# A change to a kernel

A Trainium2 kernel in raw Bass. Each change is traced through the code before it is run; then its result is given, and at the end why.

## The inputs

From the reference program:

~~~python
kernel_name = 'mk_conv_preact_d2_conv_nchw128_485cb5'
~~~

The reference program's inputs, by name, type and shape:

~~~text
x: float32 [16, 128, 128, 128]
L0_conv_w_in: float32 [256, 128]
L0_conv_b_in: float32 [256]
L0_conv_kg_w1: float32 [256, 256]
L0_conv_kg_b1: float32 [256]
L0_conv_kg_w2: float32 [2304, 256]
L0_conv_kg_b2: float32 [2304]
L0_conv_w_out: float32 [128, 256]
L0_conv_b_out: float32 [128]
L1_conv_freq_mask: float32 [1, 128, 1, 1]
L1_conv_amp_w: float32 [128, 128]
L1_conv_amp_b: float32 [128]
L1_conv_phase_w: float32 [128, 128]
L1_conv_phase_b: float32 [128]
~~~

## The kernel

This version passes the check below. Parts that the changes do not touch are left out, as marked.

~~~python
import concourse.bass as bass
from concourse import mybir
from contextlib import ExitStack
F32 = mybir.dt.float32
F16 = mybir.dt.float16
ALU = mybir.AluOpType
ACT = mybir.ActivationFunctionType
B, C, H, W = 16, 128, 128, 128
HID = 2 * C
TAPS = 9
ROWS = 8
SP = ROWS * W
TP = SP // 2
STRIPS = H // ROWS
N = B * STRIPS
PW = W + 2
RING = 32
XS_SLOTS = 23
LAG1 = 19
SIDE = 56
EXTRA = 2
NB = TAPS - 1 - EXTRA
CW = W - SIDE
STATS = (B - 1) * STRIPS
GROUP = 4
EPS = 1e-5
def conv_preact_kernel(nc, x, w_in_t, b_in, w1_t, b1, w2_t, b2, w_out_t, b_out, mask, amp_w, amp_b,
                       ph_w, ph_b, cos_m, sin_m, group_m, ident_m, valid_m, out):
    ctx = ExitStack()
    with ctx:
        def sb(name, shape, dt=F32):
            return ctx.enter_context(nc.sbuf_tensor(name, shape, dt))
        def pb(name, shape):
            return ctx.enter_context(nc.psum_tensor(name, shape, F32))
        def sem(name):
            return ctx.enter_context(nc.semaphore(name))
        vectors = sb("vectors", [C, 304])
        taken = [0]
        def few(n):
            taken[0] += n
            return vectors[:, taken[0] - n:taken[0]]
        X = sb("X", [C, XS_SLOTS * SP])
        XS = sb("XS", [C, SP])
        hi = sb("hi", [C, RING, W], F16)
        lo = sb("lo", [C, RING, W], F16)
        xh = sb("xh", [C, RING + 2, PW])
        side = sb("side", [C, RING + 2, SIDE + 2])
        tsum = sb("tsum", [C, SP])
        tprod = sb("tprod", [C, SP])
        wm = sb("wm", [C, 2, 2, SP])
        zt = sb("zt", [C, 2, TP])
        w2p = sb("w2p", [C, 2, 2, TAPS, HID], F16)
        w1t = sb("w1t", [C, 2, HID])
        wint = sb("wint", [C, HID])
        wn = sb("wn", [C, HID])
        woutt = sb("woutt", [C, 2, C])
        ident = sb("ident", [C, C])
        groupm = sb("groupm", [C, C])
        lt = sb("lt", [C, C])
        lpt = sb("lpt", [C, 2, C])
        valid = sb("valid", [64, 6, CW], F16)
        wa = sb("wa", [C, 2, 2, TAPS * C], F16)
        wtmp = sb("wtmp", [C, 3 * C])
        wb = sb("wb", [C, 2, 2, HID], F16)
        vb = sb("vb", [64, 2, C], F16)
        bx = sb("bx", [C, 64])
        bh = sb("bh", [C, TAPS], F16)
        hv = sb("hv", [C, 2, 4], F16)
        bk = few(TAPS)
        zero = few(1)
        binp = few(2)
        b1p = few(2)
        b2p = few(2 * TAPS)
        boutp = few(1)
        cl = few(1)
        lb = few(2)
        beta = few(2)
        bp = [few(2), few(2)]
        kk = [few(2 * TAPS), few(2 * TAPS)]
        sumx, sqx = few(STRIPS), few(STRIPS)
        sum1, sq1 = few(4 * STRIPS), few(STRIPS)
        pooled = few(2)
        pm = few(4)
        hcx = few(2)
        kraw = few(4 * TAPS)
        spent = few(3 * STRIPS)
        st = {}
        for who in ("x", "1"):
            st[who] = {k: few(n) for k, n in
                       (("agg", 2), ("gm", 2), ("t", 1), ("v", 1), ("ln", 1), ("r0", 1), ("r", 1), ("mm", 2))}
        bnx = wm[:, 0, 0, 0:12 * STRIPS].rearrange("p (t s) -> p t s", s=6)
        w2t = X[:, STRIPS * SP:STRIPS * SP + 2 * TAPS * HID].rearrange("p (k t o) -> p k t o", k=2, t=TAPS)
        cosm, sinm, ampw, phw = (wm[:, 1, 0, i * C:(i + 1) * C] for i in range(4))
        m1 = wm[:, 1, 0, 4 * C:6 * C]
        small = wm[:, 1, 0, 6 * C:6 * C + 4]
        maskp, ampb, phb, nphb = (small[:, i:i + 1] for i in range(4))
        psA = pb("psA", [C, 2, TP])
        accB = pb("accB", [C, SP])
        psBO = pb("psBO", [C, 2, TP])
        psB, psO = psBO[:, 0, :], psBO[:, 1, :]
        accS = pb("accS", [C, TP])
        psL = pb("psL", [C, TP])
        s_const = sem("s_const")
        s_xin = [sem(f"s_xin{j}") for j in range(4)]
        s_first = [sem(f"s_first{n}") for n in range(STRIPS)]
        s_sin = sem("s_sin")
        s_out = [sem(f"s_out{j}") for j in range(4)]
        s_zero = sem("s_zero")
        s_valid = sem("s_valid")
        s_hi = sem("s_hi")
        s_lo = sem("s_lo")
        s_xm = sem("s_xm")
        s_xe = sem("s_xe")
        s_cv = sem("s_cv")
        s_tap = sem("s_tap")
        s_st = sem("s_st")
        s_t0 = sem("s_t0")
        s_t1 = sem("s_t1")
        s_ta = sem("s_ta")
        s_ks0 = sem("s_ks0")
        s_wa = sem("s_wa")
        s_wB = sem("s_wB")
        s_wS = sem("s_wS")
        s_om = sem("s_om")
        s_x1 = sem("s_x1")
        s_lm = sem("s_lm")
        s_re = sem("s_re")
        s_add = sem("s_add")
        s_b0 = sem("s_b0")
        s_sx = sem("s_sx")
        s_bx = sem("s_bx")
        s_b1 = sem("s_b1")
        hk = {}
        for who in ("x", "1"):
            for k in ("agg", "mom", "gps", "gsb", "var", "ln", "r0", "r", "pool"):
                hk[who + k] = sem(f"s_{who}_{k}")
        s_wn = sem("s_wn")
        s_pps = sem("s_pps")
        s_psb = sem("s_psb")
        s_pl = sem("s_pl")
        s_hps = sem("s_hps")
        s_hcx = sem("s_hcx")
        s_hvh = sem("s_hvh")
        s_hvl = sem("s_hvl")
        s_ks = sem("s_ks")
        s_w2in = [sem(f"s_w2in{k}") for k in range(2)]
        s_w2h = sem("s_w2h")
        s_w2l = sem("s_w2l")
        s_kps = sem("s_kps")
        s_ksb = sem("s_ksb")
        s_kk = sem("s_kk")
        s_bxr = sem("s_bxr")
        s_bst = sem("s_bst")
        s_beta = sem("s_beta")
        s_tps = sem("s_tps")
        s_vst = sem("s_vst")
        s_kbc = sem("s_kbc")
        s_wt = sem("s_wt")
        s_wsh = sem("s_wsh")
        s_wsl = sem("s_wsl")
        s_wbh = sem("s_wbh")
        s_wbl = sem("s_wbl")
        s_lps = sem("s_lps")
        s_lpt = sem("s_lpt")
        s_lb = sem("s_lb")
        s_i = sem("s_i")
        s_j = sem("s_j")
        s_chain = {who: sem(f"s_chain_{who}") for who in ("x", "1")}
        s_fin = sem("s_fin")
        s_fre = sem("s_fre")
        consts = [
            (cosm, cos_m), (sinm, sin_m), (ampw, amp_w), (phw, ph_w), (maskp, mask), (ampb, amp_b),
            (phb, ph_b), (groupm[:], group_m), (ident[:], ident_m), (valid[:], valid_m), (wint[:], w_in_t),
            (binp[:], b_in), (b1p[:], b1), (b2p[:], b2), (boutp[:], b_out), (w1t[:], w1_t),
            (woutt[:], w_out_t),
        ]
        block = ctx.enter_context(nc.Block())
        def strip(n):
            return X[:, n % XS_SLOTS * SP:(n % XS_SLOTS + 1) * SP]
        def half(n, t):
            return strip(n)[:, t * TP:(t + 1) * TP]
        def rows_of(ap):
            return ap.rearrange("p (r c) -> p r c", c=W)
        def conv_out(t):
            return psA[:, t, 0:4 * CW].rearrange("p (r c) -> p r c", c=CW)
        def conv_mish(n, t):
            return rows_of(wm[:, n % 2, 0, t * TP:(t + 1) * TP])[:, :, SIDE:W]
        def side_out():
            return accS[:, 0:ROWS * SIDE].rearrange("p (r c) -> p r c", c=SIDE)
        def stat_strips(n):
            if n < 5:
                return (2 * n, 2 * n + 1)
            return (n + 5,) if n + 5 < STATS else ()
        def small_bank(t):
            return psA[:, t, :]
        def early_bank(n, t):
            return ((psB, psO), (psL[:], psA[:, 1, :]))[n][t]
        def early_side(n):
            return (accS[:, 0:ROWS * (SIDE + 1)], accB[:, 0:ROWS * (SIDE + 1)])[n]
        def final_pair(s):
            return (accB[:], psA[:].rearrange("p t c -> p (t c)"), psBO[:].rearrange("p t c -> p (t c)"))[s % 3]
        def final_z(s):
            return wm[:, s // 2 % 2, s % 2, :]
        @block.sync
        def _(eng):
            def load_x(n):
                b, s = n // STRIPS, n % STRIPS
                if n >= XS_SLOTS:
                    m = n - XS_SLOTS
                    eng.wait_ge(s_out[m % 4], 16 * (m // 4 + 1))
                else:
                    eng.wait_ge(s_w2l, 2)
                eng.dma_start(strip(n), x[b, :, s * SP:(s + 1) * SP]).then_inc(s_xin[n % 4], 16)
            def load_stat(c):
                if c > 0:
                    eng.wait_ge(s_sx, c)
                    eng.wait_ge(s_bx, c)
                b, s = 1 + c // STRIPS, c % STRIPS
                eng.dma_start(XS[:], x[b, :, s * SP:(s + 1) * SP]).then_inc(s_sin, 16)
            def store(m):
                b, s = m // STRIPS, m % STRIPS
                eng.wait_ge(s_add, 2 * m + 2)
                eng.dma_start(out[b, :, s * SP:(s + 1) * SP], strip(m)).then_inc(s_out[m % 4], 16)
            for n in range(STRIPS):
                eng.dma_start(strip(n), x[0, :, n * SP:(n + 1) * SP]).then_inc(s_first[n], 16)
                if n == 1:
                    for dst, src in consts:
# ... lines 228 to 236 left out
                for c in stat_strips(n):
                    if c + 1 < STATS:
                        load_stat(c + 1)
            for m in range(N - LAG1 - 1, N - STRIPS):
                store(m)
            for s in range(STRIPS):
                m = N - STRIPS + s
                eng.wait_ge(s_fin, s + 1)
                eng.dma_start(out[B - 1, :, s * SP:(s + 1) * SP], strip(m)).then_inc(s_out[m % 4], 16)
            for j in range(4):
                eng.wait_ge(s_out[j], 16 * (N // 4))
                eng.wait_ge(s_xin[j], 16 * (N - STRIPS) // 4)
            eng.wait_ge(s_sin, 16 * STATS)
        @block.scalar
        def _(eng):
            act = nc.scalar.activation
            def moments(who, i):
                sums, squares = ((sumx, sqx) if who == "x" else
                                 (sum1[:, i % 2 * 2 * STRIPS:(i % 2 + 1) * 2 * STRIPS], sq1))
                agg = st[who]["agg"]
                eng.wait_ge(s_bx if who == "x" else s_b1, STRIPS * (i if who == "x" else i + 1))
                if i > (who == "x"):
                    eng.wait_ge(hk[who + "pool"], i)
                act(spent[:, 0:sums.shape[1]], sums[:], ACT.Copy, scale=1.0 / (H * W), accum_out=agg[:, 0:1])
                act(spent[:, 2 * STRIPS:3 * STRIPS], squares[:], ACT.Copy, scale=1.0 / (H * W),
                    accum_out=agg[:, 1:2]).then_inc(hk[who + "mom"], 1)
                eng.wait_ge(hk[who + "mom"], i + 1)
            def stats_group(who, i, ps):
                eng.wait_ge(hk[who + "gps"], i + 1)
                act(st[who]["gm"][:], ps[:, 0:2], ACT.Copy).then_inc(hk[who + "gsb"], 1)
            def stats_rstd(who, i):
                d = st[who]
                eng.wait_ge(hk[who + "var"], i + 1)
                act(d["ln"][:], d["v"][:], ACT.Ln).then_inc(hk[who + "ln"], 1)
                eng.wait_ge(hk[who + "ln"], i + 1)
                act(d["r0"][:], d["ln"][:], ACT.Exp, scale=-0.5).then_inc(hk[who + "r0"], 1)
            def pooled_out(i, ps):
                eng.wait_ge(s_pps, i + 1)
                act(pm[:], ps[:, 0:4], ACT.Copy).then_inc(s_psb, 1)
            def hidden_out(i, ps):
                eng.wait_ge(s_hps, i + 1)
                act(hcx[:, 0:1], ps[:, 0:1], ACT.Relu, bias=b1p[:, 0:1])
                act(hcx[:, 1:2], ps[:, 1:2], ACT.Relu, bias=b1p[:, 1:2]).then_inc(s_hcx, 1)
                eng.wait_ge(s_hcx, i + 1)
                act(hv[:, :, 1], hcx[:], ACT.Copy).then_inc(s_hvh, 1)
            def kernels_out(i, ps):
                eng.wait_ge(s_kps, i + 1)
                act(kraw[:], ps[:, 0:4 * TAPS], ACT.Copy).then_inc(s_ksb, 1)
            def bias_out(i, ps):
                eng.wait_ge(s_tps, i + 1)
                act(vb[:, i % 2, :], ps[0:64, 0:C], ACT.Copy).then_inc(s_vst, 1)
                act(spent[:, 0:TAPS], bk[:], ACT.Copy, accum_out=beta[:, i % 2:i % 2 + 1]).then_inc(s_beta, 1)
                eng.wait_ge(s_beta, i + 1)
            def taps_high(i, u):
                eng.wait_ge(s_wt, 3 * i + u + 1)
                act(wa[:, i % 2, 0, 3 * u * C:3 * (u + 1) * C], wtmp[:], ACT.Copy).then_inc(s_wsh, 1)
            def weights_high(i):
                eng.wait_ge(s_wn, i + 1)
                act(wb[:, i % 2, 0, :], wn[:], ACT.Copy).then_inc(s_wbh, 1)
            def layer1_bias(i, ps):
                eng.wait_ge(s_lps, i + 1)
                act(lb[:, i % 2:i % 2 + 1], ps[:, 0:1], ACT.Identity, bias=cl[:, 0:1], scale=-1.0).then_inc(s_lb, 1)
            def edge_row(ring, n, src, bias):
                s, j, pw = n % STRIPS, n % 4, ring.shape[2]
                if s == 0:
                    act(ring[:, 0, :], zero.broadcast_to([C, pw]), ACT.Copy)
                elif s == STRIPS - 1:
                    act(ring[:, RING + 1, :], zero.broadcast_to([C, pw]), ACT.Copy)
                elif j == 0 or j == 3:
                    dst = ring[:, RING + 1 if j == 0 else 0, 1:(1 + W if pw == PW else pw)]
                    act(dst, src, ACT.Identity, bias=bias)
            def cast(n):
                if n < STRIPS:
                    eng.wait_ge(s_first[n], 16)
                else:
                    eng.wait_ge(s_xin[n % 4], 16 * (n // 4 - 3))
                if n >= 3:
                    eng.wait_ge(s_cv, 2 * (n - 3) + 1)
                if n >= 4:
                    eng.wait_ge(s_xm, 3 * (n - 4) + 3)
                j = n % 4
                act(hi[:, 8 * j:8 * j + 8, :], rows_of(strip(n)), ACT.Copy).then_inc(s_hi, 1)
            def evacuate(n, t, bank=None):
                eng.wait_ge(s_xm, 3 * n + t + 1)
                i, j = n // STRIPS, n % 4
                if t == 0:
                    if n >= 3:
                        eng.wait_ge(s_tap, NB * (n - 2))
                    if n % STRIPS == 0:
                        eng.wait_ge(s_pl, i + 1)
                ps = rows_of(psB if bank is None else bank)
                b1 = bp[i % 2][:, 1:2]
                if (j == 0 and t == 0) or (j == 3 and t == 1):
                    edge_row(xh, n, ps[:, t * 3, :], bias=b1)
                r0 = 8 * j + 4 * t + 1
                act(xh[:, r0:r0 + 4, 1:1 + W], ps, ACT.Identity, bias=b1).then_inc(s_xe, 1)
            def evacuate_side(n, at=None):
                eng.wait_ge(s_xm, 3 * n + 3)
                if n >= 3:
                    eng.wait_ge(s_st, 8 * (n - 2))
                i, j = n // STRIPS, n % 4
                ps = (psB[:, 0:ROWS * (SIDE + 1)] if at is None else at).rearrange("p (r c) -> p r c", c=SIDE + 1)
                b0 = bp[i % 2][:, 0:1]
                edge_row(side, n, ps[:, 0 if j == 0 else ROWS - 1, :], bias=b0)
                act(side[:, 8 * j + 1:8 * j + 9, 1:2 + SIDE], ps, ACT.Identity, bias=b0).then_inc(s_xe, 1)
            def tap_product(n, k):
                i, j = n // STRIPS, n % 4
                eng.wait_ge(s_xe, 3 * n + 2)
                eng.wait_ge(s_kk, i + 1)
                if k == 0:
                    if n >= 1:
                        eng.wait_ge(s_tap, NB * (n - 1) + 1)
                    dst, done = tsum, s_t0
                else:
                    if k >= 2:
                        eng.wait_ge(s_ta, EXTRA * n + k - 1)
                    elif n >= 3:
                        eng.wait_ge(s_b1, n - 2)
                    dst, done = tprod, s_t1
                act(rows_of(dst[:]), xh[:, 8 * j:8 * j + 8, k:k + W], ACT.Copy,
                    scale=kk[i % 2][:, TAPS + k:TAPS + k + 1]).then_inc(done, 1)
            def first_tap_side(n):
                i, j = n // STRIPS, n % 4
                eng.wait_ge(s_xe, min(3 * n + 6, 3 * N))
                eng.wait_ge(s_kk, i + 1)
                if n >= 1:
                    eng.wait_ge(s_wS, n)
                act(side_out(), side[:, 8 * j:8 * j + 8, 0:SIDE], ACT.Copy,
                    scale=kk[i % 2][:, 0:1]).then_inc(s_ks0, 1)
            def mish_conv(n, t):
                if n >= 2:
                    eng.wait_ge(s_om, 2 * (n - 2) + t + 1)
                eng.wait_ge(s_cv, 2 * n + t + 1)
                par = n // STRIPS % 2
                act(conv_mish(n, t), conv_out(t), ACT.Mish, bias=beta[:, par:par + 1]).then_inc(s_wa, 1)
            def mish_side(n):
                if n >= 2:
                    eng.wait_ge(s_om, 2 * (n - 1))
                eng.wait_ge(s_st, 8 * (n + 1))
                act(rows_of(wm[:, n % 2, 0, :])[:, :, 0:SIDE], side_out(), ACT.Mish).then_inc(s_wS, 1)
            def mish_taps(n):
                if n >= 2:
                    eng.wait_ge(s_om, 2 * (n - 1))
                eng.wait_ge(s_tap, NB * (n + 1))
                act(wm[:, n % 2, 1, :], accB[:], ACT.Mish).then_inc(s_wB, 1)
            def sum_x(c):
                eng.wait_ge(s_sin, 16 * (c + 1))
                if c >= 1:
                    eng.wait_ge(s_sx, c)
                    if c % STRIPS == 0:
                        eng.wait_ge(hk["xmom"], c // STRIPS + 1)
                act(XS[:], XS[:], ACT.Copy, accum_out=sumx[:, c % STRIPS:c % STRIPS + 1]).then_inc(s_sx, 1)
            def squares_x(c):
                eng.wait_ge(s_sx, c + 1)
                act(XS[:], XS[:], ACT.Square, accum_out=sqx[:, c % STRIPS:c % STRIPS + 1]).then_inc(s_bx, 1)
            def squares_1(n):
                s = n % STRIPS
                eng.wait_ge(s_x1, 2 * n + 2)
                eng.wait_ge(s_ta, EXTRA * min(n + 3, N))
                if n >= N - 2:
                    eng.wait_ge(s_b1, n)
                act(tprod[:], strip(n), ACT.Square, accum_out=sq1[:, s:s + 1]).then_inc(s_b1, 1)
            def relu(m, t):
                i = m // STRIPS
                if m % STRIPS + t == 0:
                    eng.wait_ge(s_lb, i + 1)
                eng.wait_ge(s_lm, 2 * m + t + 1)
                if m >= 1:
                    eng.wait_ge(s_add, 2 * m + t - 1)
                act(zt[:, t, :], psL[:], ACT.Relu, bias=lb[:, i % 2:i % 2 + 1]).then_inc(s_re, 1)
            nc.scalar.preload_act_table_set("mish")
            eng.wait_ge(s_const, 16 * len(consts))
            eng.wait_ge(s_i, 1)
            act(m1[:, 0:C], small_bank(0)[:, 0:C], ACT.Copy, scale=maskp)
            act(m1[:, C:2 * C], small_bank(0)[:, C:2 * C], ACT.Copy, scale=maskp)
            act(nphb, phb, ACT.Copy, scale=-1.0).then_inc(s_j, 1)
            eng.wait_ge(s_i, 2)
            act(lt[:], small_bank(0)[:, 0:C], ACT.Copy, scale=1.0 / C)
            act(cl[:], small_bank(0)[:, C:C + 1], ACT.Copy, scale=1.0 / C).then_inc(s_j, 1)
            eng.wait_ge(s_j, 2)
            eng.wait_ge(s_zero, 5)
            cast(0)
            cast(1)
            stats_group("x", 0, small_bank(0))
            stats_rstd("x", 0)
            pooled_out(0, small_bank(0))
            weights_high(0)
            hidden_out(0, small_bank(0))
            for k in range(2):
                eng.wait_ge(s_w2in[k], 16)
                act(w2p[:, 0, k], w2t[:, k], ACT.Copy).then_inc(s_w2h, 1)
            kernels_out(0, small_bank(0))
            bias_out(0, small_bank(0))
            for u in range(3):
                taps_high(0, u)
            for n in range(2):
                for t in range(2):
                    evacuate(n, t, early_bank(n, t))
                evacuate_side(n, early_side(n))
            for k in range(EXTRA + 1):
                tap_product(0, k)
            def slot(n):
                b, s, m = n // STRIPS, n % STRIPS, n - LAG1
                if s == 11 and b < B - 1:
                    moments("x", b + 1)
                if n >= 1:
                    mish_side(n - 1)
                first_tap_side(n)
                if n >= 1:
                    mish_conv(n - 1, 1)
                if s == 13 and b < B - 1:
                    hidden_out(b + 1, small_bank(1))
                if s == 14 and b < B - 1:
                    bias_out(b + 1, small_bank(1))
                if n + 2 < N:
                    cast(n + 2)
                if s == 12 and b < B - 1:
                    stats_rstd("x", b + 1)
                if s == 2 and b >= 1:
                    stats_rstd("1", b - 1)
                if n >= 2:
                    squares_1(n - 2)
                if s == 1 and b >= 1:
                    moments("1", b - 1)
                if s == 13 and b < B - 1:
                    weights_high(b + 1)
                if s == 15 and b < B - 1:
                    taps_high(b + 1, 0)
                    taps_high(b + 1, 1)
                if n + 1 < N:
                    tap_product(n + 1, 0)
                    tap_product(n + 1, 1)
                mish_conv(n, 0)
                if m >= 0:
                    relu(m, 0)
                stats = stat_strips(n)
                for c in stats[0:1]:
                    sum_x(c)
                if n + 2 < N:
                    evacuate(n + 2, 0)
                if n + 1 < N:
                    for k in range(2, EXTRA + 1):
                        tap_product(n + 1, k)
                for c in stats[0:1]:
                    squares_x(c)
                if b < B - 1:
                    if s == 11:
                        stats_group("x", b + 1, small_bank(0))
                    if s == 12:
                        pooled_out(b + 1, small_bank(0))
                    if s == 13:
                        kernels_out(b + 1, small_bank(0))
                if b >= 1:
                    if s == 1:
                        stats_group("1", b - 1, small_bank(0))
                    if s == 2:
                        layer1_bias(b - 1, small_bank(0))
                if n + 2 < N:
                    evacuate(n + 2, 1)
                mish_taps(n)
                if n + 2 < N:
                    evacuate_side(n + 2)
                if s == 15 and b < B - 1:
                    taps_high(b + 1, 2)
                if m >= 0:
                    relu(m, 1)
                for c in stats[1:2]:
                    sum_x(c)
                    squares_x(c)
            for n in range(N):
                slot(n)
            mish_side(N - 1)
            mish_conv(N - 1, 1)
            for m in range(N - LAG1, N - STRIPS):
                for t in range(2):
                    relu(m, t)
            squares_1(N - 2)
            squares_1(N - 1)
            moments("1", B - 1)
            stats_group("1", B - 1, small_bank(0))
            stats_rstd("1", B - 1)
            layer1_bias(B - 1, small_bank(0))
            eng.wait_ge(s_lb, B)
            for s in range(STRIPS):
                eng.wait_ge(s_lm, 2 * (N - STRIPS) + 2 * s + 2)
                if s >= 4:
                    eng.wait_ge(s_fin, s - 3)
                act(final_z(s), final_pair(s), ACT.Relu, bias=lb[:, (B - 1) % 2:(B - 1) % 2 + 1]).then_inc(s_fre, 1)
        @block.tensor
        def _(eng):
            mm = nc.tensor.matmul
            def group_moments(who, i, ps):
                eng.wait_ge(hk[who + "mom"], i + 1)
                mm(ps[:, 0:2], groupm[:], st[who]["agg"][:], start=True, stop=True).then_inc(hk[who + "gps"], 1)
            def pooled_products(i, ps):
                eng.wait_ge(hk["xr"], i + 1)
                for h in range(2):
                    last = mm(ps[:, 2 * h:2 * h + 2], wint[:, h * C:(h + 1) * C], st["x"]["mm"][:],
                              start=True, stop=True)
                last.then_inc(s_pps, 1)
            def hidden(i, ps):
                eng.wait_ge(s_pl, i + 1)
                for h in range(2):
                    for k in range(2):
                        last = mm(ps[:, h:h + 1], w1t[:, k, h * C:(h + 1) * C], pooled[:, k:k + 1],
                                  start=(k == 0), stop=(k == 1))
                last.then_inc(s_hps, 1)
            def kernels(i, ps):
                eng.wait_ge(s_hvl, i + 1)
                for h in range(2):
                    for tap in range(TAPS):
                        o = ps[:, 2 * (h * TAPS + tap):2 * (h * TAPS + tap) + 2]
                        for k in range(2):
                            mm(o, w2p[:, 0, k, tap, h * C:(h + 1) * C], hv[:, k, 0:2], start=(k == 0), stop=False)
                            last = mm(o, w2p[:, 1, k, tap, h * C:(h + 1) * C], hv[:, k, 1:3],
                                      start=False, stop=(k == 1))
                last.then_inc(s_kps, 1)
            def bias_rows(i, ps):
                eng.wait_ge(s_bxr, i + 1)
                mm(ps[0:64, 0:C], bx[:], ident[:], start=True, stop=True).then_inc(s_tps, 1)
            def spread(i, u, ps):
                eng.wait_ge(s_kk, i + 1)
                for v in range(3):
                    tap = 3 * u + v
                    last = mm(ps[:, v * C:(v + 1) * C], kk[i % 2][:, tap:tap + 1].broadcast_to([C, C]), ident[:],
                              start=True, stop=True)
                last.then_inc(s_kbc, 1)
            def layer1_mean(i, ps):
                eng.wait_ge(hk["1r"], i + 1)
                mm(ps[:, 0:1], lt[:], st["1"]["mm"][:, 1:2], start=True, stop=True).then_inc(s_lps, 1)
            ORDER = (4, 0, 1, 2, 3, 5, 6, 7, 8)
            def pieces(n, t, dy):
                s, j = n % STRIPS, n % 4
                rows = [r for r in range(4) if 0 <= 8 * s + 4 * t + r + dy - 1 < H]
                at = [(8 * j + 4 * t + r + dy - 1) % RING for r in rows]
                cut = [q for q in range(1, len(rows)) if at[q] != at[q - 1] + 1]
                ends = [0] + cut + [len(rows)]
                return [(rows[a], at[a], e - a) for a, e in zip(ends, ends[1:])]
            def conv(n, t, part):
                i, s = n // STRIPS, n % STRIPS
                o = conv_out(t)
                for tap in ORDER[part]:
# ... lines 579 to 583 left out
                    wl = wa[:, i % 2, 1, tap * C:(tap + 1) * C]
                    for w, src in ((wh, hi), (wh, lo), (wl, hi)):
                        todo = pieces(n, t, dy)
                        for r, at, q in todo:
                            last = mm(o[:, r:r + q, 0:cols], w, src[:, at:at + q, SIDE + dx - 1:SIDE + dx - 1 + cols],
                                      start=(tap == ORDER[0] and w is wh and src is hi), stop=(tap == ORDER[-1] and w is wl and r == todo[-1][0]))
                    if tap == ORDER[0]:
                        if s + t == 0:
                            mm(o, vb[:, i % 2, :], valid[:, 0:4, :], start=False, stop=False)
                        elif s == STRIPS - 1 and t == 1:
                            mm(o, vb[:, i % 2, :], valid[:, 2:6, :], start=False, stop=False)
                        else:
                            mm(o[:, :, CW - 1:CW], vb[:, i % 2, :], valid[:, 1:5, CW - 1:CW], start=False, stop=False)
                    if tap == ORDER[-1]:
                        last.then_inc(s_cv, 1)
            def product_b(n, t, bank=None):
                i, j = n // STRIPS, n % 4
                if t == 0:
                    eng.wait_ge(s_lo, n + 1)
                    if n % STRIPS == 0:
                        eng.wait_ge(s_wbl, i + 1)
                if bank is None:
                    eng.wait_ge(s_xe, 3 * n + t)
                o, r0 = psB if bank is None else bank, 8 * j + 4 * t
                xhi = hi[:, r0:r0 + 4, :]
                xlo = lo[:, r0:r0 + 4, :]
                mm(o, wb[:, i % 2, 0, C:HID], xhi, start=True, stop=False)
                mm(o, wb[:, i % 2, 0, C:HID], xlo, start=False, stop=False)
                mm(o, wb[:, i % 2, 1, C:HID], xhi, start=False, stop=True).then_inc(s_xm, 1)
            def product_side(n, at=None):
                i, j = n // STRIPS, n % 4
                if at is None:
                    eng.wait_ge(s_xe, 3 * n + 2)
                o = psB[:, 0:ROWS * (SIDE + 1)] if at is None else at
                xhi = hi[:, 8 * j:8 * j + 8, 0:SIDE + 1]
                xlo = lo[:, 8 * j:8 * j + 8, 0:SIDE + 1]
                mm(o, wb[:, i % 2, 0, 0:C], xhi, start=True, stop=False)
                mm(o, wb[:, i % 2, 0, 0:C], xlo, start=False, stop=False)
                mm(o, wb[:, i % 2, 1, 0:C], xhi, start=False, stop=True).then_inc(s_xm, 1)
            def product_out(n, t):
                eng.wait_ge(s_wa, 2 * n + t + 1)
                eng.wait_ge(s_wB, n + 1)
                eng.wait_ge(s_wS, n + 1)
                if n + t >= 1:
                    eng.wait_ge(s_x1, 2 * n + t)
                for h in range(2):
                    last = mm(psO, woutt[:, h, :], wm[:, n % 2, h, t * TP:(t + 1) * TP], start=(h == 0), stop=(h == 1))
                last.then_inc(s_om, 1)
            def layer1(m, t):
                i = m // STRIPS
                if m % STRIPS + t == 0:
                    eng.wait_ge(s_lpt, i + 1)
                if m + t >= 1:
                    eng.wait_ge(s_re, 2 * m + t)
                mm(psL[:], lpt[:, i % 2, :], half(m, t), start=True, stop=True).then_inc(s_lm, 1)
# ... lines 639 to 664 left out
            def small_0(n):
                b, s = n // STRIPS, n % STRIPS
                if 13 <= s and b < B - 1:
                    eng.wait_ge(s_wa, 2 * n)
                    if s == 13:
                        hidden(b + 1, small_bank(1))
                    if s == 14:
                        bias_rows(b + 1, small_bank(1))
                    if s == 15:
                        spread(b + 1, 1, small_bank(1))
            def bank_1_free(n):
                b, s = n // STRIPS, n % STRIPS
                if n == 0:
                    eng.wait_ge(s_xe, 5)
                else:
                    eng.wait_ge(s_wa, 2 * n)
                if b < B - 1:
# ... lines 682 to 729 left out
            def slot(n):
                m = n - LAG1
                bank_0_free(n)
                if n % STRIPS == 0:
                    eng.wait_ge(s_vst, n // STRIPS + 1)
                eng.wait_ge(s_lo, min(n + 2, N))
                conv(n, 0, slice(0, 5))
                small_0(n)
# ... lines 738 to 779 left out
        def _(eng):
            V = nc.vector
            def moments_0():
                agg = st["x"]["agg"]
                eng.wait_ge(s_b0, 2 * STRIPS)
                V.bn_aggr(agg[:], bnx).then_inc(hk["xagg"], 1)
                eng.wait_ge(hk["xagg"], 1)
                V.scalar_tensor_tensor(out=agg[:, 1:2], in0=agg[:, 0:1], scalar=agg[:, 0:1],
                                       in1=agg[:, 1:2], op0=ALU.mult, op1=ALU.add).then_inc(hk["xmom"], 1)
            def tap_matrices(i, u, ps):
                eng.wait_ge(s_wn, i + 1)
                eng.wait_ge(s_kbc, 3 * i + u + 1)
                if 3 * i + u >= 1:
                    eng.wait_ge(s_wsl, 3 * i + u)
                V.tensor_tensor(wtmp[:].rearrange("p (k o) -> p k o", o=C),
                                ps[:, 0:3 * C].rearrange("p (k o) -> p k o", o=C),
                                wn[:, None, 0:C].broadcast_to([C, 3, C]), ALU.mult).then_inc(s_wt, 1)
            def tap(n, q):
                i, j, k = n // STRIPS, n % 4, EXTRA + q
                if q == 1:
                    eng.wait_ge(s_ta, EXTRA * (n + 1))
                    if n >= 1:
                        eng.wait_ge(s_wB, n)
                else:
                    eng.wait_ge(s_tap, NB * n + q - 1)
                dy, dx = k // 3, k % 3
                if q == 1 and EXTRA < 2:
                    eng.wait_ge(s_xe, 3 * n + 2)
                if dy == 2:
                    eng.wait_ge(s_xe, min(3 * n + 4, 3 * N))
                V.scalar_tensor_tensor(out=rows_of(accB[:]), in0=xh[:, 8 * j + dy:8 * j + dy + 8, dx:dx + W],
                                       scalar=kk[i % 2][:, TAPS + k:TAPS + k + 1],
                                       in1=rows_of((tsum if q == 1 else accB)[:]),
                                       op0=ALU.mult, op1=ALU.add).then_inc(s_tap, 1)
            def side_tap(n, k):
                i, j = n // STRIPS, n % 4
                if k == 1:
                    eng.wait_ge(s_ks0, n + 1)
                else:
                    eng.wait_ge(s_st, 8 * n + k - 1)
                dy, dx = k // 3, k % 3
                V.scalar_tensor_tensor(out=side_out(), in0=side[:, 8 * j + dy:8 * j + dy + 8, dx:dx + SIDE],
                                       scalar=kk[i % 2][:, k:k + 1], in1=side_out(),
                                       op0=ALU.mult, op1=ALU.add).then_inc(s_st, 1)
            def residual(n, t):
                eng.wait_ge(s_om, 2 * n + t + 1)
                i, s = n // STRIPS, n % STRIPS
                if i >= 2 and s + t == 0:
                    eng.wait_ge(hk["1mom"], i - 1)
                k = i % 2 * 2 * STRIPS + 2 * s + t
                V.scalar_tensor_tensor(out=half(n, t), in0=psO, scalar=boutp[:, 0:1], in1=half(n, t),
                                       op0=ALU.add, op1=ALU.add, accum_out=sum1[:, k:k + 1]).then_inc(s_x1, 1)
# ... lines 832 to 836 left out
            for c in range(2 * STRIPS):
                if c % 2 == 0:
                    eng.wait_ge(s_first[c // 2], 16)
                V.bn_stats(bnx[:, c, :], half(c // 2, c % 2)).then_inc(s_b0, 1)
            moments_0()
# ... lines 842 to 878 left out
            for t in range(2):
                residual(N - 1, t)
            for s in range(STRIPS):
                m = N - STRIPS + s
                eng.wait_ge(s_fre, s + 1)
                V.tensor_tensor(strip(m), strip(m), final_z(s), ALU.add).then_inc(s_fin, 1)
        @block.gpsimd
        def _(eng):
            P = nc.gpsimd
            s_px, s_p1 = s_chain["x"], s_chain["1"]
            def variance(who, i, s):
                d = st[who]
                eng.wait_ge(hk[who + "gsb"], i + 1)
                P.tensor_tensor(d["t"][:], d["gm"][:, 0:1], d["gm"][:, 0:1], ALU.mult).then_inc(s, 1)
                eng.wait_ge(s, 7 * i + 1)
                P.tensor_tensor(d["t"][:], d["gm"][:, 1:2], d["t"][:], ALU.subtract).then_inc(s, 1)
                eng.wait_ge(s, 7 * i + 2)
                P.tensor_scalar(d["v"][:], d["t"][:], EPS, None, ALU.add).then_inc(hk[who + "var"], 1)
            def rstd(who, i, s):
                d = st[who]
                eng.wait_ge(hk[who + "r0"], i + 1)
                P.tensor_tensor(d["t"][:], d["r0"][:], d["r0"][:], ALU.mult).then_inc(s, 1)
                eng.wait_ge(s, 7 * i + 3)
                P.tensor_tensor(d["t"][:], d["t"][:], d["v"][:], ALU.mult).then_inc(s, 1)
                eng.wait_ge(s, 7 * i + 4)
                P.tensor_scalar(d["t"][:], d["t"][:], -0.5, 1.5, ALU.mult, ALU.add).then_inc(s, 1)
                eng.wait_ge(s, 7 * i + 5)
                P.tensor_tensor(d["r"][:], d["r0"][:], d["t"][:], ALU.mult).then_inc(s, 1)
                P.tensor_tensor(d["mm"][:, 0:1], d["agg"][:, 0:1], d["gm"][:, 0:1], ALU.subtract).then_inc(hk[who + "pool"], 1)
                eng.wait_ge(s, 7 * i + 6)
                eng.wait_ge(hk[who + "pool"], i + 1)
                P.tensor_tensor(d["mm"][:, 0:1], d["mm"][:, 0:1], d["r"][:], ALU.mult).then_inc(s, 1)
                P.tensor_tensor(d["mm"][:, 1:2], d["gm"][:, 0:1], d["r"][:], ALU.mult).then_inc(hk[who + "r"], 1)
                eng.wait_ge(s, 7 * i + 7)
                eng.wait_ge(hk[who + "r"], i + 1)
            def fold(i):
                if i > 0:
                    eng.wait_ge(s_wt, 3 * i)
                P.tensor_scalar(wn[:], wint[:], st["x"]["r"][:, 0:1], None, ALU.mult).then_inc(s_wn, 1)
            def pool_bias(i):
                pv = pm[:].rearrange("p (h a) -> p a h", a=2)
                eng.wait_ge(s_psb, i + 1)
                P.tensor_tensor(pooled[:], pv[:, 0, :], binp[:], ALU.add)
                P.tensor_tensor(bp[i % 2][:], binp[:], pv[:, 1, :], ALU.subtract).then_inc(s_pl, 1)
            def hidden_low(i):
                eng.wait_ge(s_hvh, i + 1)
                P.tensor_tensor(hv[:, :, 0], hcx[:], hv[:, :, 1], ALU.subtract).then_inc(s_hvl, 1)
            def kernel_bias(i):
                k2 = kk[i % 2]
                eng.wait_ge(s_ksb, i + 1)
                kv = kraw[:].rearrange("p (k a) -> p a k", a=2)
                P.tensor_tensor(k2[:], kv[:, 0, :], kv[:, 1, :], ALU.add).then_inc(s_ks, 1)
                eng.wait_ge(s_ks, i + 1)
                P.tensor_tensor(k2[:], k2[:], b2p[:], ALU.add).then_inc(s_kk, 1)
                eng.wait_ge(s_kk, i + 1)
                eng.wait_ge(s_pl, i + 1)
                P.tensor_scalar(bk[:], k2[:, 0:TAPS], bp[i % 2][:, 0:1], None, ALU.mult).then_inc(s_bst, 1)
                eng.wait_ge(s_bst, 2 * i + 1)
                P.tensor_copy(bh[:], bk[:]).then_inc(s_bst, 1)
                eng.wait_ge(s_bst, 2 * i + 2)
                P.tensor_copy(bx[:, 0:TAPS], bh[:])
                P.tensor_tensor(bx[:, 32:32 + TAPS], bk[:], bh[:], ALU.subtract).then_inc(s_bxr, 1)
            def taps_low(i, u):
                eng.wait_ge(s_wsh, 3 * i + u + 1)
                part = slice(3 * u * C, 3 * (u + 1) * C)
                P.tensor_tensor(wa[:, i % 2, 1, part], wtmp[:], wa[:, i % 2, 0, part], ALU.subtract).then_inc(s_wsl, 1)
            def weights_low(i):
                eng.wait_ge(s_wbh, i + 1)
                P.tensor_tensor(wb[:, i % 2, 1, :], wn[:], wb[:, i % 2, 0, :], ALU.subtract).then_inc(s_wbl, 1)
            def fold_1(i):
                P.tensor_scalar(lpt[:, i % 2, :], lt[:], st["1"]["r"][:, 0:1], None, ALU.mult).then_inc(s_lpt, 1)
            def cast(n):
                j = n % 4
                eng.wait_ge(s_hi, n + 1)
                P.tensor_tensor(lo[:, 8 * j:8 * j + 8, :], rows_of(strip(n)), hi[:, 8 * j:8 * j + 8, :],
                                ALU.subtract).then_inc(s_lo, 1)
            def tap_add(n, k):
                eng.wait_ge(s_t0, n + 1)
                eng.wait_ge(s_t1, EXTRA * n + k)
                if k >= 2:
                    eng.wait_ge(s_ta, EXTRA * n + k - 1)
                P.tensor_tensor(tsum[:], tsum[:], tprod[:], ALU.add).then_inc(s_ta, 1)
            def add(m, t):
                eng.wait_ge(s_re, 2 * m + t + 1)
                P.tensor_tensor(half(m, t), half(m, t), zt[:, t, :], ALU.add).then_inc(s_add, 1)
            eng.wait_ge(s_const, 16 * len(consts))
            eng.wait_ge(s_zero, 5)
            cast(0)
            cast(1)
            variance("x", 0, s_px)
            rstd("x", 0, s_px)
            fold(0)
            pool_bias(0)
            weights_low(0)
            hidden_low(0)
            kernel_bias(0)
            for u in range(3):
                taps_low(0, u)
            for k in range(1, EXTRA + 1):
                tap_add(0, k)
            def slot(n):
                b, s, m = n // STRIPS, n % STRIPS, n - LAG1
                eng.wait_ge(s_tap, NB * n + 1)
                if m >= 1:
                    add(m - 1, 1)
                if n + 2 < N:
                    cast(n + 2)
                if b < B - 1:
                    if s == 12:
                        rstd("x", b + 1, s_px)
                        fold(b + 1)
                    if s == 13:
                        hidden_low(b + 1)
                        weights_low(b + 1)
                    if s == 15:
                        taps_low(b + 1, 0)
                        taps_low(b + 1, 1)
                if s == 2 and b >= 1:
                    rstd("1", b - 1, s_p1)
                    fold_1(b - 1)
                if n + 1 < N:
                    tap_add(n + 1, 1)
                if m >= 0:
                    add(m, 0)
                if n + 1 < N:
                    for k in range(2, EXTRA + 1):
                        tap_add(n + 1, k)
                if b < B - 1:
                    if s == 11:
                        variance("x", b + 1, s_px)
                    if s == 12:
                        pool_bias(b + 1)
                    if s == 13:
                        kernel_bias(b + 1)
                    if s == 15:
                        taps_low(b + 1, 2)
                if s == 1 and b >= 1:
                    variance("1", b - 1, s_p1)
            for n in range(N):
                slot(n)
            add(N - LAG1 - 1, 1)
            for m in range(N - LAG1, N - STRIPS):
                for t in range(2):
                    add(m, t)
            variance("1", B - 1, s_p1)
            rstd("1", B - 1, s_p1)
            fold_1(B - 1)
def _layout(inputs):
    import numpy as np
    n = lambda k: np.asarray(inputs[k])
    halves = lambda v: np.ascontiguousarray(v.reshape(2, C).T)
    k_in = lambda m: np.ascontiguousarray(m.reshape(2, C, -1).transpose(1, 0, 2))
    a = {}
    a["x"] = n("x").reshape(B, C, H * W)
    a["w_in_t"] = np.ascontiguousarray(n("L0_conv_w_in").T)
    a["b_in"] = halves(n("L0_conv_b_in"))
    a["w1_t"] = k_in(n("L0_conv_kg_w1").T)
    a["b1"] = halves(n("L0_conv_kg_b1"))
    w2 = n("L0_conv_kg_w2").reshape(HID, TAPS, HID).transpose(2, 1, 0)
    a["w2_t"] = np.ascontiguousarray(w2.reshape(2, C, TAPS, HID).transpose(1, 0, 2, 3))
    a["b2"] = np.ascontiguousarray(n("L0_conv_kg_b2").reshape(2, C, TAPS).transpose(1, 0, 2).reshape(C, 2 * TAPS))
    a["w_out_t"] = k_in(n("L0_conv_w_out").T)
    a["b_out"] = n("L0_conv_b_out").reshape(C, 1)
    a["mask"] = n("L1_conv_freq_mask").reshape(C, 1)
    a["amp_w"] = n("L1_conv_amp_w")
    a["amp_b"] = n("L1_conv_amp_b").reshape(C, 1)
    a["ph_w"] = n("L1_conv_phase_w")
    a["ph_b"] = n("L1_conv_phase_b").reshape(C, 1)
    f = (np.arange(C) + C // 2) % C
    angle = 2 * np.pi * (f[:, None] * np.arange(C)[None, :] % C) / C
    a["cos_m"] = np.cos(angle).astype(np.float32)
    a["sin_m"] = np.sin(angle).astype(np.float32)
    g = np.arange(C) // GROUP
    a["group_m"] = ((g[:, None] == g[None, :]) / GROUP).astype(np.float32)
    a["ident_m"] = np.eye(C, dtype=np.float32)
    v = np.zeros((64, 6, W), np.float16)
    for tap in range(TAPS):
        dy, dx = tap // 3, tap % 3
        m = np.ones((6, W))
        if dy == 0:
            m[0] = 0
        if dy == 2:
            m[5] = 0
        if dx == 0:
            m[:, 0] = 0
        if dx == 2:
            m[:, W - 1] = 0
        v[tap] = v[32 + tap] = m
    a["valid_m"] = np.ascontiguousarray(v[:, :, SIDE:])
    return a
def kernel(**inputs):
    import numpy as _np
    import concourse.bacc as _bacc
    from concourse.bass_utils import run_bass_kernel_spmd as _run
    nc = _bacc.Bacc("TRN2", target_bir_lowering=False, num_devices=1)
    arrays, args = {}, {}
    for name, a in _layout(inputs).items():
        arrays[f"in_{name}_dram"] = a
        args[name] = nc.dram_tensor(f"in_{name}_dram", a.shape, mybir.dt.from_np(a.dtype), kind="ExternalInput").ap()
    out = nc.dram_tensor("out_0_dram", (B, C, H * W), F32, kind="ExternalOutput").ap()
# ... lines 1079 to 1082 left out
~~~

## The check

Each version is built for the chip and then run in the instruction-level simulator with its race detector on. The run must end, and the outputs must be finite and agree with the reference within bounds. A version can fail by a data race, a semaphore race, a deadlock, NaN or inf, wrong values, a read of memory that it has not written, or a refusal by the build. The simulator fills memory that was never written with NaN and refuses most reads of bytes that still belong to an earlier tile.

## Change 1, to the kernel above

~~~diff
--- before.py
+++ after.py
@@ -107,7 +107,7 @@
         s_out = [sem(f"s_out{j}") for j in range(4)]
         s_zero = sem("s_zero")
         s_valid = sem("s_valid")
-        s_hi = sem("s_hi")
+        s_hi = [sem(f"s_hi{j}") for j in range(4)]
         s_lo = sem("s_lo")
         s_xm = sem("s_xm")
         s_xe = sem("s_xe")
@@ -305,17 +305,6 @@
                 elif j == 0 or j == 3:
                     dst = ring[:, RING + 1 if j == 0 else 0, 1:(1 + W if pw == PW else pw)]
                     act(dst, src, ACT.Identity, bias=bias)
-            def cast(n):
-                if n < STRIPS:
-                    eng.wait_ge(s_first[n], 16)
-                else:
-                    eng.wait_ge(s_xin[n % 4], 16 * (n // 4 - 3))
-                if n >= 3:
-                    eng.wait_ge(s_cv, 2 * (n - 3) + 1)
-                if n >= 4:
-                    eng.wait_ge(s_xm, 3 * (n - 4) + 3)
-                j = n % 4
-                act(hi[:, 8 * j:8 * j + 8, :], rows_of(strip(n)), ACT.Copy).then_inc(s_hi, 1)
             def evacuate(n, t, bank=None):
                 eng.wait_ge(s_xm, 3 * n + t + 1)
                 i, j = n // STRIPS, n % 4
@@ -415,8 +404,6 @@
             act(cl[:], small_bank(0)[:, C:C + 1], ACT.Copy, scale=1.0 / C).then_inc(s_j, 1)
             eng.wait_ge(s_j, 2)
             eng.wait_ge(s_zero, 5)
-            cast(0)
-            cast(1)
             stats_group("x", 0, small_bank(0))
             stats_rstd("x", 0)
             pooled_out(0, small_bank(0))
@@ -448,8 +435,6 @@
                     hidden_out(b + 1, small_bank(1))
                 if s == 14 and b < B - 1:
                     bias_out(b + 1, small_bank(1))
-                if n + 2 < N:
-                    cast(n + 2)
                 if s == 12 and b < B - 1:
                     stats_rstd("x", b + 1)
                 if s == 2 and b >= 1:
@@ -947,9 +932,22 @@
                 P.tensor_tensor(wb[:, i % 2, 1, :], wn[:], wb[:, i % 2, 0, :], ALU.subtract).then_inc(s_wbl, 1)
             def fold_1(i):
                 P.tensor_scalar(lpt[:, i % 2, :], lt[:], st["1"]["r"][:, 0:1], None, ALU.mult).then_inc(s_lpt, 1)
+            def high(n):
+                b, s, j = n // STRIPS, n % STRIPS, n % 4
+                if n >= 3:
+                    eng.wait_ge(s_cv, 2 * (n - 3) + 1)
+                if n >= 4:
+                    eng.wait_ge(s_xm, 3 * (n - 4) + 3)
+                    eng.wait_ge(s_lo, n - 3)
+                eng.dma_start(hi[:, 8 * j:8 * j + 8, :].rearrange("p r c -> p (r c)"),
+                              x[b, :, s * SP:(s + 1) * SP]).then_inc(s_hi[j], 16)
             def cast(n):
                 j = n % 4
-                eng.wait_ge(s_hi, n + 1)
+                eng.wait_ge(s_hi[j], 16 * (n // 4 + 1))
+                if n < STRIPS:
+                    eng.wait_ge(s_first[n], 16)
+                else:
+                    eng.wait_ge(s_xin[n % 4], 16 * (n // 4 - 3))
                 P.tensor_tensor(lo[:, 8 * j:8 * j + 8, :], rows_of(strip(n)), hi[:, 8 * j:8 * j + 8, :],
                                 ALU.subtract).then_inc(s_lo, 1)
             def tap_add(n, k):
@@ -963,6 +961,9 @@
                 P.tensor_tensor(half(m, t), half(m, t), zt[:, t, :], ALU.add).then_inc(s_add, 1)
             eng.wait_ge(s_const, 16 * len(consts))
             eng.wait_ge(s_zero, 5)
+            high(0)
+            high(1)
+            high(2)
             cast(0)
             cast(1)
             variance("x", 0, s_px)
@@ -1003,6 +1004,8 @@
                 if n + 1 < N:
                     for k in range(2, EXTRA + 1):
                         tap_add(n + 1, k)
+                if n + 3 < N:
+                    high(n + 3)
                 if b < B - 1:
                     if s == 11:
                         variance("x", b + 1, s_px)
~~~

### Trace

1. Hunks in order.
 - `s_hi` becomes four semaphores, `s_hi0` to `s_hi3`.
 - Scalar `cast` is removed, with its waits on `s_first`/`s_xin`, `s_cv`, `s_xm` and its increment of `s_hi`.
 - Its calls `cast(0)`, `cast(1)` and `cast(n + 2)` are removed.
 - gpsimd gains `high(n)`, a DMA from `x` (fp32 DRAM) into eight rows of `hi` (fp16). gpsimd `cast` now waits on `s_hi[j]` and on the load of strip n.
 - The prologue calls `high(0..2)`; slot n calls `high(n + 3)` after the last `tap_add`.

2. Operand legality. The destination is `hi[:, 8*j:8*j+8, :]`, flattened to [128, 1024] contiguous fp16. The source `x[b, :, s*SP:(s+1)*SP]` is [128, 1024] fp32. Partitions are dim 0 and the last dim is contiguous on both sides. The dtypes differ, and the Trainium skill's DMA page ties a cast during DMA to the GpSimd queue, which is the issuer. For n=255, b=15 and s=15, so the slice ends at 16384, in bounds.

3. Does every `high` exist once, before its `cast`? The prologue issues 0, 1, 2; slot 0 issues 3; slot 100 issues 103; slot 252 issues 255; slots 253 to 255 issue none. Slot n casts n+2, whose DMA was issued in slot n-1 (slot 0: by the prologue). All 256 are covered.

4. Completion counts. `cast(n)` waits `s_hi[j] >= 16*(n//4+1)`: n=0 gives 16, n=4 gives 32, n=255 gives 16*64=1024 on j=3. Strips 3, 7, ..., 255 are 64 DMAs of 16, so the last count is exact. Can two DMAs share one semaphore in flight, the hazard the DMA page warns of? `high(n)` waits `s_lo >= n-3`, so `cast(n-4)` has completed, and that cast waited for the full count of the previous DMA on the same j. No wait can be met by a mixture.

5. Overwriting `hi`. `high(4)` writes rows 0..7, last holding strip 0. The readers of strip 0 are `conv(0, *)`, `conv(1, 0)` with dy=0 (row 7), `product_b(0, *)`, `product_side(0)` and gpsimd `cast(0)`. `high(4)` waits `s_cv >= 3`, which is `conv(1,0)` complete; `s_xm >= 3`, all three products of strip 0; `s_lo >= 1`, the cast. `conv(1,1)` starts at row 8+4-1=11, so it never touches rows 0..7. For n=32 the same gives `s_cv >= 59`, `s_xm >= 87`, `s_lo >= 29`. The DMA does not follow Pool program order, and the new `s_lo` wait, which is present, puts it behind the cast.
 For n=3 only `s_cv >= 1` applies: rows 24..31 have no earlier strip.

6. Overwriting `lo`. gpsimd `cast(n)` used to receive the PE guard through scalar's waits and `s_hi`. Now `high(n)` executes `s_cv >= 2*(n-3)+1` and `s_xm >= 3*(n-4)+3` on gpsimd itself, before `cast(n)` in that stream. The guard survives.

7. First read by PE. `product_b(n,0)` waits `s_lo >= n+1`; the conv slot waits `s_lo >= min(n+2, N)`. `cast(n)` increments `s_lo` only after waiting for the complete `hi` DMA, so PE sees both arrays. Some lines of `conv` and `slot` are left out; the printed waits already carry this order.

8. Reading the strip. `cast` subtracts DMA-made `hi` from `strip(n)`. For n<16 it waits `s_first[n] >= 16`; n=16 waits `s_xin[0] >= 16`; n=255 waits `s_xin[3] >= 16*60=960`. Strips 19, 23, ..., 255 are 60 loads, so it matches. Bytes from `x` and from the strip are the same input; `residual` changes the strip only after `s_om`, which depends on conv and hence on `s_lo`. A different cast rounding would mostly be recovered in `lo`, since `lo` is the difference from the actual `hi`.

9. Orders that the removed scalar waits gave others.
 - Scalar `squares_1` reads the strip after `s_x1`, itself after conv and cast.
 - `s_cv >= 2*(n-1)+1` in scalar slot n was already required by `mish_conv(n-1, 0)` in slot n-1. `s_xm >= 3*(n-2)+3` was already required by `evacuate_side(n-2)`.
 - Could two `load_x` calls on one `s_xin` now overlap? After the first 23 strips, `load_x(n+4)` waits for the store of strip n-19, which waits for `add(n-19,1)`. That add is in gpsimd slot n+1, after `cast(n)` in slot n-2 waited `s_xin` for strip n.
 - For strips 16..22 the placement of loads in the sync loop is left out. The visible `load_stat(c + 1)` waits `s_bx`; scalar `squares_x` of slot n follows `evacuate(n+2,0)`, which needs `product_b(n+2,0)` and therefore `cast(n+2)`. So the knowledge the stat waits gave sync remains, now through gpsimd.

10. Can `high(n+3)` deadlock? It waits in slot n for `s_cv >= 2n+1`, `s_xm >= 3n-3+3=3n`, `s_lo >= n`. At n=0 that is `s_cv >= 1`: `conv(0,0)` needs `s_lo >= 2`, `s_vst >= 1` and the first weights, all fed by gpsimd prologue work that precedes. `s_lo >= n` is satisfied by earlier casts. In a middle slot with m>=0, `add(m,0)` already waited for `relu(m,0)`, which scalar issues after `mish_conv(n,0)`, so `s_cv >= 2n+1` is already true.
 The delicate slots put gpsimd statistics after `high`. In slot 11, `variance` comes after `high(14)`, which needs only `conv(11,0)`. In slot 12, `pool_bias` comes after `high(15)`; `hidden` in PE slot 13 needs it, while `conv(12,0)` is earlier. In slot 13, `hidden_low` precedes `high(16)` and `kernel_bias` follows, feeding slots 14 and 15. In slot 15, `taps_low(b+1,2)` follows `high(18)` and feeds the next batch's weights, not `conv(15,0)`. `bank_0_free` is left out; no printed line makes `conv(n,0)` depend on the gpsimd tail of slot n.

11. Other gpsimd orders formerly learned from `s_hi`. `fold` waits `s_wt`; `kernel_bias` waits `s_ksb`, which scalar increments after the previous `bias_out` read `bk`; `add` waits `s_re`; `tap_add` waits `s_t0`/`s_t1`. None rested on `s_hi`.

12. Space and end. No buffer grows, and three extra semaphores stay below the 256 on the core, of which some are reserved. Every `hi` DMA is awaited by its cast, so none is outstanding at the end. DVE two-port work may delay descriptor generation, by the SBUF page, but that costs time, not order.

13. The riskiest new access is the DMA write of `hi` over rows of strip n-4. It is closed by `eng.wait_ge(s_cv, 2 * (n - 3) + 1)` together with the `s_xm` and `s_lo` waits. The next risk is a cycle through the wait in the middle of gpsimd's slot, and the printed order breaks it. The remaining doubt lies in left-out bank waits and sync load placement. The forecast is a pass.

Verdict before the run: it passes the check (chance of passing: 87 in 100).

### Result

The version passed the check. It also gave the right result on a Trainium2 chip.

## Why change 1 passed

A near version failed with a semaphore race:

~~~text
SemaphoreRace: Pool (I-50393) waits for semaphore $128 s_hi >= 16, which can be met by Pool (I-50389) (incremented it to 16) and also by Pool (I-50391) (incremented it to 48): on hardware the wait may pass after either.
~~~

From that version to this one:

~~~diff
--- before.py
+++ after.py
@@ -108,5 +108,5 @@
         s_zero = sem("s_zero")
         s_valid = sem("s_valid")
-        s_hi = sem("s_hi")
+        s_hi = [sem(f"s_hi{j}") for j in range(4)]
         s_lo = sem("s_lo")
         s_xm = sem("s_xm")
@@ -941,8 +941,8 @@
                     eng.wait_ge(s_lo, n - 3)
                 eng.dma_start(hi[:, 8 * j:8 * j + 8, :].rearrange("p r c -> p (r c)"),
-                              x[b, :, s * SP:(s + 1) * SP]).then_inc(s_hi, 16)
+                              x[b, :, s * SP:(s + 1) * SP]).then_inc(s_hi[j], 16)
             def cast(n):
                 j = n % 4
-                eng.wait_ge(s_hi, 16 * (n + 1))
+                eng.wait_ge(s_hi[j], 16 * (n // 4 + 1))
                 if n < STRIPS:
                     eng.wait_ge(s_first[n], 16)
~~~

The place most likely to break is the completion count of the `hi` DMAs. The prologue issues `high(0)`, `high(1)` and `high(2)` without waiting for each other, and a DMA's increments arrive separately from the engines that carry it. The Trainium skill's DMA page says that two DMAs in flight on one semaphore can satisfy a wait before the earlier one has landed.

The near version had exactly that: one `s_hi` for every strip. Its message says that the Pool wait `s_hi >= 16` can be met by I-50389 (to 16) and by I-50391 (to 48). The value 16 fits `cast(0)`, and 48 fits the third DMA, `high(2)`; this pairing is likely, since the message gives only ids.

Here `then_inc(s_hi[j], 16)` and `eng.wait_ge(s_hi[j], 16 * (n // 4 + 1))` give strips 0, 1 and 2 separate semaphores. Reuse of one comes four strips later: `high(n)` first waits `s_lo >= n - 3`, so `cast(n - 4)` has ended, and that cast waited for the full count of the earlier DMA. For j = 3 the last count is 16 × 64 = 1024.

The same `s_lo` wait, with those on `s_cv` and `s_xm`, also protects the old rows of `hi` from being overwritten.

The trace in hindsight. Step 4 decided it: it asked whether two DMAs share one semaphore in flight and closed that with `s_lo >= n-3` and the per-`j` count. This is the near version's fault and its remedy.

Steps 7, 9 and 10 touched left-out lines: the remainder of `conv` and `slot`, the sync load placement for strips 16 to 22, and `bank_0_free`. The pass settles the last two doubts for the simulator, and the separate chip run gave the right result. Step 12 put the semaphores below the 256 on the core, of which some are reserved, without adding them up; the printed declarations give 108 with the change. Step 8's remark on a different cast rounding was an argument about `lo` rather than a measured fact; the result was right on the chip.

To carry over. When a cast is turned into DMAs issued ahead, check for each completion semaphore whose DMAs are waited for one by one, as on `s_hi[j]` here, that the next DMA on it cannot be issued before the previous DMA's full count has been waited for, by the consumer or by another wait that the issue follows. Then check that the waits of the removed engine code still precede each overwrite.
